# A change to a kernel

A Trainium2 kernel in Tile. Each change is traced through the code before it is run; then its result is given, and at the end why.

## The inputs

From the reference program:

~~~python
kernel_name = 'mk_gnn_preln_d1_gnn_r8_1a4c0d'
_drawn_inputs = setup_inputs
def setup_inputs(seed: int=0):
    np.random.seed(seed)
    _w = jnp.asarray
    def _rec_inputs():
        import jax
        import jax.numpy as jnp
        _gk = jax.random.key(seed)
        x = -0.0005121 + 1.001 * jax.random.normal(jax.random.fold_in(_gk, 1), (6250, 64), jnp.float32)
        _s = jax.random.randint(jax.random.fold_in(_gk, 2), (100000,), 0, 6250, jnp.int32)
        _d = jax.random.randint(jax.random.fold_in(_gk, 3), (100000,), 0, 6250, jnp.int32)
        _loop = jnp.arange(6250, dtype=jnp.int32)
        src = jnp.concatenate([_s, _d, _loop])
        dst = jnp.concatenate([_d, _s, _loop])
        _o = jnp.argsort(dst, stable=True)
        src = src[_o]
        dst = dst[_o]
        edge_attr_64 = -8.16379e-05 + 0.999858 * jax.random.normal(jax.random.fold_in(_gk, 12), (206250, 64), jnp.float32)
        return (x, src, dst, edge_attr_64)
    x, src, dst, edge_attr_64 = _rec_inputs()
    def _L0_gnn_setup():
        import jax, jax.numpy as jnp
        import numpy as np
        N_NODES = 6250
        N_EDGES = 200000
        HID = 64
        key = jax.random.key(seed)
        ks = jax.random.split(key, 8)
        node_feat = jax.random.normal(ks[0], (N_NODES, HID), dtype=jnp.float32)
        edge_feat = jax.random.normal(ks[1], (N_EDGES, HID), dtype=jnp.float32)
        src = jax.random.randint(ks[2], (N_EDGES,), 0, N_NODES, dtype=jnp.int32)
        dst = jax.random.randint(ks[3], (N_EDGES,), 0, N_NODES, dtype=jnp.int32)
        s1 = 1.0 / np.sqrt(HID)
        s2 = 1.0 / np.sqrt(2 * HID)
        W1 = jax.random.uniform(ks[4], (HID, 2 * HID), jnp.float32, -s1, s1)
        b1 = jax.random.uniform(ks[5], (2 * HID,), jnp.float32, -s1, s1)
        W2 = jax.random.uniform(ks[6], (2 * HID, HID), jnp.float32, -s2, s2)
        b2 = jax.random.uniform(ks[7], (HID,), jnp.float32, -s2, s2)
        return {'node_feat': node_feat, 'edge_feat': edge_feat, 'src': src, 'dst': dst, 'W1': W1, 'b1': b1, 'W2': W2, 'b2': b2}
    _L0_gnn_all = _L0_gnn_setup()
    _L0_gnn_in = {k: v for k, v in _L0_gnn_all.items() if k in ('W1', 'b1', 'W2', 'b2')}
    del _L0_gnn_all
    return {'x': x, 'src': src, 'dst': dst, 'edge_attr_64': edge_attr_64, 'L0_gnn_W1': _L0_gnn_in['W1'], 'L0_gnn_b1': _L0_gnn_in['b1'], 'L0_gnn_W2': _L0_gnn_in['W2'], 'L0_gnn_b2': _L0_gnn_in['b2']}
def setup_inputs(seed=0):
    import zlib
    import numpy as np
    out = dict(_drawn_inputs(seed))
    spreads = {}
    factors = {'L0_gnn_b1': 7.07, 'L0_gnn_b2': 3.761}
    for name, (base, spread) in spreads.items():
        noise = np.random.default_rng([zlib.crc32(name.encode()), seed]).standard_normal(out[name].shape)
        drawn = base * np.exp(spread * noise) if base else spread * noise
        out[name] = jnp.asarray(drawn.astype(out[name].dtype))
    for name, factor in factors.items():
        out[name] = (out[name] * factor).astype(out[name].dtype)
    return out
~~~

## The kernel

This version passes the check below. Parts that the changes do not touch are left out, as marked.

~~~python
import struct
from contextlib import ExitStack
import concourse.bass as bass
import concourse.tile as tile
from concourse import mybir
from concourse.bass import ds
from concourse.masks import make_identity
from concourse._compat import with_exitstack
F32 = mybir.dt.float32
BF16 = mybir.dt.bfloat16
I32 = mybir.dt.int32
I16 = mybir.dt.int16
U8 = mybir.dt.uint8
F8 = mybir.dt.float8e5
F32R = mybir.dt.float32r
AF = mybir.ActivationFunctionType
OP = mybir.AluOpType
AX = mybir.AxisListType
PSUM = bass.MemoryType.PSUM
P = 128
N = 6250
E = 206250
D = 64
HID = 128
EPS = 1e-5
NP = 126
J = 8
G = -(-E // (P * J))
GN = 256
GB = 2
W = 42
CN = 42
JQ = 4
JP = 3
CT = JQ * JP
CE = CT * P
CQ = JP * P
QS = (0, 9, 20, 24)
WQ = 18
QP = 32
assert WQ <= QP and JQ * QP == 128 and QS[-1] + WQ == CN
WR = 64
WR_BITS = 6
ACOLS = N + W + WR
GP = 20
GA = G - GP
EA = GA * P * J
JL = 4
assert (E - (G - 1) * P * J) <= P * JL and J % JL == 0
HI = 49
LO_BITS = 7
DST_BITS = 13
V = 3
SLOTS = 127
NX = 14
BT = 84
BN = V * BT
NW = 23
SB = 3
ST = 6
STEPS = BT // ST
FRESH = 8
SC = ST * V
TURNS = (13, 8, 3)
TURN = ((0, "k"), (1, "0"), (2, "1"), (2, "v"), (3, "p"))
SPLITS = (10, 15, 17)
CLEARS = (61, 47, 33, 19, 18)
# ... lines 68 to 83 stand in the diff
WPC = 64
TILES = (NW - 1) * BT + BTL
NWIN = TILES - NX
NS = NWIN * V
IC = -(-NWIN // P)
PC = -(-IC // 2)
FAR = 16383
NC = NS // CN
CV = CN // V
assert NC * CN == NS and BN % CN == 0 and CV * V == CN and NX == CV
RC = P // JQ
NT = -(-NC // RC)
L1 = 256
NR = GN * P * J // L1 // P
Q1 = 64
QA = Q1 + P
assert Q1 % 32 == 0 and Q1 + 96 <= GA < QA
DUMP = N + 2
A8 = 8
WS = 4
WL = 2
WE = 4
MARK = 0x4300
DIGIT_BITS = 0x4200
ONE = 0x3c
TOP = 0x60
HOTS = 3
ROWS = 3
EB = 36
HT = 18
R = 7 * EB
assert EB % HT == 0 and HT % ST == 0 and 32 * WS == P and 32 * WL >= HI and STEPS % 2 == 0 and FRESH % 2 == 0
HEAD_US = 1.7
STEP_US = 1.04
GATHER_US = 2.0
WORDS_US = 1.7
LAND_US = 4.0
NEED_P = N - 31 * GP - 6
OPENING_US = 8.0
def four_bytes(byte):
    return struct.unpack("<f", bytes([byte] * 4))[0]
@with_exitstack
def gnn_kernel(ctx: ExitStack, tc: tile.TileContext, x, src_t, dst_t, dst_g, edge, w1, b1, w2, b2, out):
    nc = tc.nc
    start = [b * BN - (NX * V if b > SB else 0) for b in range(NW)] + [NS]
    while start[-1] < N:
        start.append(min(start[-1] + BN, N))
    NB = len(start) - 1
    pairs = [(start[b + 1] - start[b]) // 2 for b in range(NB)]
    assert max(pairs) == NP and 2 * sum(pairs) == N
    def nodes(b):
        return start[b + 1] - start[b]
    def columns_of_block(b):
        return BN if b < NW - 1 else BTL * V
    def block_of(n):
        b = min(n // STEPS, NW - 1)
        return b, n - b * STEPS
    consts = ctx.enter_context(tc.tile_pool(name="consts", bufs=1))
    dram = ctx.enter_context(tc.tile_pool(name="dram", bufs=1, space=bass.MemoryType.DRAM))
    ps = ctx.enter_context(tc.tile_pool(name="ps", bufs=2, space=PSUM))
    work = ctx.enter_context(tc.tile_pool(name="work", bufs=2))
    small = ctx.enter_context(tc.tile_pool(name="small", bufs=1))
    table = dram.tile([HI * P, D], F32, name="table")
    packed = dram.tile([QA * P * J, 1], I32, name="packed")
    packed_1 = dram.tile([(Q1 + 1) * P * J, 1], I32, name="packed_1")
    agg = consts.tile([P, ACOLS], F32, name="sums")
    h2 = consts.tile([P, HI, 2 * D], F32R, name="h2")
    kq = consts.tile([P, 2, R, 2, 2], BF16, name="kq")
    kv = consts.tile([P, R, 2, 2], BF16, name="kv")
    hotb = consts.tile([P, HOTS, HT, (WS + WL) * A8], I32, name="hotb")
    late = ctx.enter_context(tc.tile_pool(name="late", bufs=1))
    pools = [tc.tile_pool(name=n, bufs=1, reuse_waits="tile") for n in ("lists", "other")]
    pr = pools[0].__enter__()
    order = tc.manual_schedule()
    order.__enter__()
    firsts_i = small.tile([P, NR], I32, name="firsts_i")
    nc.sync.dma_start(firsts_i.unsqueeze(2), dst_g.rearrange("q h (r k) -> q (h r) k", k=L1)[:, :, 0:1])
    src = pr.tile([P, GA * J], I32, name="src")
    dstn = pr.tile([P, 2, P * J], I32, name="dstn")
    dst_rows = dst_g.rearrange("q h k -> (q h) k")
# ... lines 164 to 179 left out
    starts = small.tile([1, NT * RC], F32, name="starts")
# ... lines 181 to 213 left out
    for k, of in enumerate((1.0 - W, 0.5, WQ - 0.5)):
        nc.gpsimd.memset(edge_w[:, k:k + 1], of)
    needed = small.tile([1, GP], F32, name="needed")
    nc.gpsimd.iota(needed, pattern=[[31, GP]], base=NEED_P, channel_multiplier=0,
                   allow_small_or_imprecise_dtypes=True)
# ... lines 219 to 275 left out
    pf = ps.tile([P, IC], F32, tag="po", name="pf", bufs=1)
# ... lines 277 to 302 left out
        at = rows_at + i * L1 if i < 11 else squares_at + (i - 11) * L1
# ... lines 304 to 314 left out
    rel = consts.tile([P, NT * RC, JQ, JP], BF16, name="rel")
# ... lines 316 to 320 left out
    cols = small.tile([P, NT + 1], F32, name="cols")
    cols_i = small.tile([P, NT], I32, name="cols_i")
# ... lines 323 to 330 left out
    def chunk_rows(c0, c1):
        px = known.pop(("s", c0))
# ... lines 333 to 342 left out
    def chunk_columns(t0, t1, tag="po", bufs=1):
        px = ps.tile([P, NT + 1], F32, tag=tag, name="pcols", bufs=bufs)
        quarters = known.pop(("q", t0))
        rows = [(t, quarters[:, (t - t0) * RC:(t - t0 + 1) * RC, :]) for t in range(t0, t1)]
        if t0 == 0:
            rows.append((NT, row_n))
        for t, of in rows:
            nc.tensor.matmul(px[:, t:t + 1], of.rearrange("o c q -> o (c q)"), ones[0:1, 0:1], start=True, stop=True)
        known["t", t0] = px
    def chunk_index(t0, t1):
        px = known.pop(("t", t0))
        nc.vector.tensor_copy(cols_i[:, t0:t1], px[:, t0:t1])
        nc.vector.tensor_scalar(cols[:, t0:t1], px[:, t0:t1], -float(CN), float(CN * EA), op0=OP.mult, op1=OP.add)
        if t0 == 0:
            nc.vector.tensor_copy(cols[:, NT:], px[:, NT:])
# ... lines 358 to 362 left out
    def chunk_nodes(t):
        dst = dsts.pop(t)
        relq = dst.bitcast(F32)
        nc.vector.tensor_scalar(relq, dst, cols[:, NT:], float(CN * RC * t), op0=OP.subtract, op1=OP.subtract)
        nc.vector.scalar_tensor_tensor(relq, iota_q, cols[:, t:t + 1], relq, op0=OP.subtract, op1=OP.max)
        known["n", t] = relq
    def chunk_turn(t):
        relq = known.pop(("n", t)).rearrange("r (p k) -> r k p", k=JP)
        pt = ps.tile([P, JP, P], F32, tag="po", name="pdst", bufs=1)
# ... lines 372 to 378 left out
    for b in range(NW):
# ... lines 380 to 383 left out
    of_block = [[u for u, unit in enumerate(units) if unit[0] == b] for b in range(NW)]
# ... lines 385 to 395 left out
            feats[u][k] = work.tile([P, CT, D], F32, name="feat", bufs=FEATS)
# ... lines 397 to 410 left out
    def chunk_sum(u, c):
        _, _, n, i = units[u]
        at = (i * GB + c) * D
        for k in range(JP):
            for q in range(JQ):
                j = q * JP + k
                nc.tensor.matmul(bank[q * QP:q * QP + WQ, at:at + D], hot_of[u][:, c, j, :], feats[u][c][:, j, :],
                                 start=(k == 0), stop=(k == JP - 1))
        for k in range(c, c + 1 if c < n - 1 else GB):
            load_chunk(u + FEATS // GB, k)
    def take_sums(b):
        n = sum(units[u][2] for u in of_block[b]) * D
# ... lines 423 to 434 left out
    def chunk_place(u):
# ... lines 436 to 446 left out
    def add_sums():
        for g, pa in to_add:
            done_at[g] = max(made)
            to = agg[:, ds(bases.pop(g), W)]
# ... lines 451 to 458 left out
    def sum_group(g, tiles):
        b = g % GB
        pa = bank[:, 512 - GB * W:].rearrange("p (b w) -> p b w", b=GB)[:, b, :]
        hot = hot_g.pop(g)
# ... lines 463 to 468 left out
        to_add.append((g, sum_p))
# ... lines 470 to 489 left out
    def norm_var(k):
        h0, h1 = thirds[k]
        nc.vector.tensor_reduce(var[:, h0:h1], squares.pop(k), AX.X, OP.add)
# ... lines 493 to 508 left out
        at = squares_at + 4 * L1 + h0 * D
# ... lines 510 to 513 left out
    def split_lower(k):
        h0, h1 = thirds[k]
        nc.vector.tensor_tensor(h2[:, h0:h1, D:], xh[:, h0:h1], uppers.pop(k), op=OP.subtract)
# ... lines 517 to 560 left out
        part, of = slice(e * P * JL // J, (e + 1) * P * JL // J), slice((G - 1) * J + e * JL, (G - 1) * J + (e + 1) * JL)
# ... lines 562 to 579 left out
    def unpack(i0, n, p, base, checked):
        words = words_of.pop(i0)[:p, :n]
# ... lines 582 to 620 left out
    def turn_values(i, p):
        code = unpacked.pop(i)
        pw = ps.tile([P, 512], F32, tag="po", name="pw", bufs=1)[:, :2 * P].rearrange("s (i k) -> s i k", k=2)
# ... lines 624 to 632 left out
    def key_copies(i, q, cols):
        pk = turned["k", i] if q == 0 else turned.pop(("k", i))
        for a, n, at in in_ring(cols):
# ... lines 636 to 639 left out
    def value_powers(i, cols):
        pw = turned.pop(("v", i))
        for a, n, at in in_ring(cols):
# ... lines 643 to 667 left out
        pn = ps.tile([P, IC], F32, tag="po", name="pnext", bufs=1)
# ... lines 669 to 671 left out
    def second_flags():
        ends, pn = flags["ends"], flags.pop("next")
# ... lines 674 to 678 left out
        prk = ps.tile([P, IC], F32, tag="po", name="prk", bufs=1)
# ... lines 680 to 684 left out
    def second_picks():
        flag, ends, prk = flags["flag"], flags["ends"], flags.pop("rank")
        fl = small.tile([P, 4, IC], F32, name="fl")
        rank, one = fl[:, 0, :], fl[:, 1, :]
        of = fl[:, 2:4, :].rearrange("p a i -> p i a")
# ... lines 690 to 698 left out
        pick, of, one = flags["pick"], flags["of"], flags["one"]
        pxn = ps.tile([P, 2 + NX], F32, tag="po", name="pxn", bufs=1)
# ... lines 701 to 706 left out
    def second_found():
        px, pn = flags.pop("found")
# ... lines 709 to 713 left out
    def second_fetch():
        queue.insert(0, (WORDS_US / 2, lambda: fetch_words(2 * PC, 1, NX, [flags.pop("i")[:, :]])))
# ... lines 716 to 720 left out
        over = ps.tile([P, 512], F32, tag="po", name="over", bufs=1)[:, :GP * J]
# ... lines 722 to 727 left out
        over = ps.tile([P, 512], F32, tag="po", name="over", bufs=1)[:, :m]
# ... lines 729 to 736 left out
        pb = ps.tile([P, 3], F32, tag="po", name="pb", bufs=1)
# ... lines 738 to 740 left out
    def limits_found():
        pb = known.pop("b")
# ... lines 743 to 754 left out
        at = work.tile([P, EB, 2, A8], BF16, name="at", bufs=1)
        of = work.tile([P, EB, 2, WE], BF16, name="of", bufs=1)
# ... lines 757 to 769 left out
        at, of = codes[j * HT // EB]
# ... lines 771 to 778 left out
    def count(n):
# ... lines 780 to 787 left out
        of = pc.bitcast(U8).rearrange("p (m h k) -> p h m k", h=WPC, k=4)
        for u, v, c in ring_runs(b, s * SC, s * SC + m * V):
            to = ring[:, :, c:c + v - u].rearrange("p h (m k) -> p h m k", k=V)
            u, v = u // V - s * ST, v // V - s * ST
            ends = (0, FIRST, own) if b < NW - 1 and s == STEPS - 2 else (0, own)
            for h, z in zip(ends, ends[1:]):
# ... lines 794 to 802 left out
    after = consts.tile([P, HI * D], F32, tag="x", name="after")
    XB = 4
    spare = {}
    at = [0]
# ... lines 807 to 810 left out
    kept = [(b, min(b + XB, NW), b // XB % 2) for b in range(0, NW, XB)] + [(NW, NB, 2)]
    xs = [cut(n * 2 * D)[:NP].rearrange("p (b k d) -> p b k d", b=n, k=2) for n in (XB, XB, NB - NW)]
# ... lines 813 to 817 left out
    hids.append(spare["by_node"][:, :BN])
    hots_p = [cut(J * W) for _ in range(GB)]
    hids.append(hots_p[0][:, :BN])
    spare["hotp"] = [a.rearrange("p (j w) -> p j w", j=J) for a in hots_p]
    SECONDS = [(SB + 1) * STEPS + FRESH + 1 + 4 * k for k in range(-(-NX // 2))]
    def add_products(b):
        pv = pvs.pop(b)
# ... lines 825 to 843 left out
        b0, b1, slot = kept[g]
        assert all(b in stored for k in range(g) if kept[k][2] == slot for b in range(*kept[k][:2]))
# ... lines 846 to 856 left out
        b0, b1, slot = kept[g]
# ... lines 858 to 864 left out
    def mlp_hidden(b, k=0):
        n = start[b + 1] - start[b]
        made[b >= NW] = start[b + 1]
# ... lines 868 to 873 left out
        po = ps.tile([P, 2, D], F32, tag="pc" if k else "po", name="po", bufs=2 if k else 1)
# ... lines 875 to 877 left out
    def mlp_add(b):
        assert b in biased
        y = xs_of[b][:pairs[b]]
        nc.vector.tensor_tensor(y, outs.pop(b)[:pairs[b]], y, op=OP.add)
# ... lines 882 to 894 left out
    def fetch_h(g):
        if g not in parts_of:
            load_h(g)
        for j in range(tiles_of(g)):
            queue.append((GATHER_US, lambda j=j: gather(
                parts_of[g][:, j, :], table[:, :], src_p[:, (g - GA) * J + j:(g - GA) * J + j + 1], OP.add)))
        queue.append((0.0, lambda: fetched.setdefault(g, pool[0])))
    fetched = {}
    def pool_until(us):
        while queue and pool[0] <= us:
            cost, f = queue.pop(0)
            pool[0] += cost
            f()
    def features_h(g):
        read_bases(g, 1)
        sum_group(g, parts_of.pop(g))
        if g + ROWS < G:
            fetch_h(g + ROWS)
    fetch_pair(0)
    for i in range(4, 11):
        fetch_row(i)
    seek(2, 2)
    norm_var(0)
    for i in range(11, IC):
        fetch_row(i)
    src_turn(1)
    norm_var(1)
    firstp = small.tile([1, GP], F32, name="firstp")
    nc.vector.tensor_copy(firstp, firstp_i[:, GA % 2:])
    pe = ps.tile([P, GP], F32, tag="po", name="pe", bufs=1)
    nc.tensor.matmul(pe, ones[0:1, :], firstp, start=True, stop=True)
    seek(4, 2)
    set_by_scalar(fixed[:, :, :WS * A8], four_bytes(ONE))
    seek(6, 1)
    nc.scalar.activation(row2, pe, AF.Copy)
    src_copy(1)
    for f in unpack_pair(0):
        f()
    turn(0, P, columns(0))
    place(2, 5)
    chunk_starts(0, 2 * RC, "pc", 2)
    norm_mean(2)
    norm_center(2)
    src_merge(1)
    everything = packed.rearrange("(q k) o -> q (k o)", k=P * J)
    nc.sync.dma_start(everything[Q1:], dstn[:, 1])
    nc.sync.dma_start(everything[:Q1], dstn[:Q1, 0])
    for g in range(GA, GA + 2):
        load_h(g)
    encode(0)
    rows_of_tiles(0)
    pools[0].__exit__(None, None, None)
    ring = ctx.enter_context(pools[1]).tile([P, HI, (STEPS + FRESH) * SC], F32R, name="ring")
    norm_var(2)
    seek(7, 4)
    norm_root()
    chunk_rows(0, 2 * RC)
    chunk_quarters(0, 2)
    chunk_columns(0, 2, "pc", 2)
    chunk_index(0, 2)
    fetch_dst(0)
    fetch_dst(1)
    fetch_pair(2)
    seek(11, 2)
    norm_scale()
    for k in range(3):
        norm_h(k)
    src_hi = late.tile([P, GP * J], I32, tag="part", name="src_hi")
    table_rows(src_p, src_hi)
    load(0)
    for g in range(GA + 2, GA + ROWS):
        load_h(g)
    load(1)
    load(2)
    before = {
        2: [lambda: [fetch_h(g) for g in range(GA, GA + ROWS)], lambda: seek(13, 2)],
        5: [lambda: chunk_nodes(0)],
        6: [lambda: chunk_turn(0)],
        8: [lambda: place(7, 8)],
        18: [find_groups],
        87: [lambda: chunk_starts(2 * RC, NC)],
        89: [lambda: chunk_rows(2 * RC, NC)],
        90: [lambda: chunk_quarters(2, NT)],
        93: [lambda: chunk_columns(2, NT)],
        95: [lambda: chunk_index(2, NT)],
        100: [lambda: outside(0), lambda: outside(1)],
        (NW - 1) * STEPS + 2: [limits],
        (NW - 1) * STEPS + 4: [limits_found],
    }
    for k, n in enumerate(CLEARS):
        before.setdefault(n, []).append(lambda k=k: clear(k, len(CLEARS)))
    for n in range(2 * RP):
        before.setdefault(106 + 14 * n, []).append(lambda n=n: inside_rel(n))
    for k in range(3):
        before.setdefault(SPLITS[k], []).append(lambda k=k: split_upper(k))
        before.setdefault(SPLITS[k] + 1, []).append(lambda k=k: split_lower(k))
    for n, f in zip(SECOND, (second_ends, second_flags, second_ranks, second_picks, second_words, second_found, second_fetch)):
        before.setdefault(n, []).append(f)
    def deadline(c):
        return c // EB * EB // ST - EB // ST + AHEAD - 1
    turns = {}
    tops = {}
    def encoded(n):
        return ((n - AHEAD) * ST // EB + 2) * EB
    def unpack_later(n, f):
        fs = []
        before.setdefault(n, []).append(lambda: fs.extend(f()))
        for k in range(4):
            before.setdefault(n + k, []).append(lambda k=k: fs[k]())
    def turn_later(n, i, p, cols):
        for k, f in TURN:
            (turns if f in "kv" else tops).setdefault(n + k, []).append(
                {"k": lambda: turn_keys(i, p), "v": lambda: turn_values(i, p), "0": lambda: key_copies(i, 0, cols),
                 "1": lambda: key_copies(i, 1, cols), "p": lambda: value_powers(i, cols)}[f])
    for i in range(1, IC):
        c0, c1 = columns(i)[0][2], columns(i)[-1][2] + columns(i)[-1][1] - columns(i)[-1][0]
        n = min((n for n in range(deadline(c0) + 1 - TURN[-1][0]) if n % STEPS in (TURNS if i > 2 else (4 * i - 2,)) and c1 - R <= encoded(n)),
                key=lambda n: (i > 2 and TURNS.index(n % STEPS), -n))
        if i > 1 and i % 2 == 0:
            ahead = 9 if i > 2 else 4
            before.setdefault(max(n - 16 - ahead, 3), []).append(lambda i=i: i > 2 and queue.insert(
                0, (WORDS_US * 2, lambda: fetch_pair(i))))
            unpack_later(n - ahead, lambda i=i: unpack_pair(i))
        assert n <= (NW - 1) * STEPS + 7
        turn_later(n, i, P, columns(i))
    n = 27
    assert n + TURN[-1][0] <= deadline(SX)
    unpack_later(n - 4, lambda: unpack(2 * PC, 1, NX, second_b, NX))
    turn_later(n, 2 * PC, NX, [(0, NX, SX)])
    for t in range(1, NT):
        n = 78 + 14 * t
        before.setdefault(n, []).append(lambda t=t: t > 1 and queue.insert(0, (GATHER_US, lambda: fetch_dst(t))))
        n = 49 if t == 1 else 87 + 14 * t
        before.setdefault(n, []).append(lambda t=t: chunk_nodes(t))
        before.setdefault(n + 3, []).append(lambda t=t: chunk_turn(t))
    def clock(n):
        return n * HEAD_US if n < STEPS else STEPS * HEAD_US + (n - STEPS) * STEP_US
    for g in range(len(kept)):
        n = 40 + 4 * g if g < 2 else 94 if kept[g][2] == 2 else XB * g * STEPS + 10
        before.setdefault(n, []).append(lambda g=g: residual(g))
        before.setdefault(min(n + 12, NSTEP - 1), []).append(lambda g=g: add_b2(g))
# ... lines 1036 to 1041 stand in the diff
        for k, f in zip((0, late, late + 1, late + 2), (mlp_hidden, mlp_product, mlp_add, mlp_store)):
# ... lines 1043 to 1056 stand in the diff
        def f():
            add_sums()
            for m in range(NW + 1, NB):
                if (start[m + 1] + 30) * (E / N) <= upto * P * J and m not in queued:
                    queued.add(m)
                    ready.append(m)
        at_step(n, f)
    assert len(PART) == FRESH + 1
    for n in range(NSTEP):
        b, s = block_of(n)
        for f in tops.get(n, []) + before.get(n, []):
            f()
        if n % 2:
            count(n)
        if n % (HT // ST) == 0:
# ... lines 1072 to 1077 stand in the diff
            add_products(b - 1)
            if b - 1 > SB:
                ready.append(b - 1)
        if n in SECONDS:
            k = SECONDS.index(n)
            add_seconds(2 * k)
            if 2 * k + 2 >= NX:
                ready[:0] = range(SB + 1)
        if s in LAYERS and ready:
            mlp(ready.pop(0), n, LAYERS[s])
        for f in later.pop(n, []) + turns.pop(n, []):
            f()
        if n >= 3:
            if s in (GROUPS if b < NW - 1 else LAST_GROUPS) and h_next < G and fetched.get(h_next, 1e9) + LAND_US <= clock(n + 2):
                group_hot(h_next)
                at_step(n + 2, features_h, h_next)
                h_next += 1
                add_later(n + 5)
            if n == 3:
                pool[0] = clock(n - 1) + OPENING_US
            pool_until(clock(n) + LAND_US)
    pool_until(2 * NSTEP * STEP_US)
    for n in sorted(later):
        for f in later[n]:
            f()
    add_sums()
    b = NW - 1
    take_sums(b)
    ends = [m for m in range(NW + 1, NB) if m not in queued and
            (start[m + 1] + 30) * (E / N) <= h_next * P * J] + ready
    queued.update(ends)
    ends = sorted(ends + [m for m in range(NW, NB) if m not in queued])
    queued.update(ends)
    rest = range(h_next, G)
    for g in rest[:GB]:
        group_hot(g)
    def last_group(g):
        add_sums()
        if g >= h_next + GB:
            group_hot(g)
        features_h(g)
    early = len([m for m in ends if m < NW])
    assert all(m < NW for m in ends[:early])
    placed = [(lambda: [chunk_place(u) for u in of_block[b]], 0)]
    pieces = []
    for m in ends[:early]:
        pieces += [(lambda m=m: mlp_hidden(m, 0), 4)] + placed + [
            (lambda m=m: mlp_product(m, 0), 2), (lambda m=m: [mlp_add(m), mlp_store(m)], 0)]
        placed = []
    pieces += placed + [(lambda g=g: last_group(g), 3) for g in rest] + [(add_sums, 3)]
    for k, m in enumerate(ends[early:], 1):
        pieces += [(lambda k=k, m=m: mlp_hidden(m, k % 3), 8), (lambda k=k, m=m: mlp_product(m, k % 3), 0),
                   (lambda m=m: [mlp_add(m), mlp_store(m)], 0)]
    whole, done, past = max(HI, sum(n for _, n in pieces)), 0, 0
    for f, n in pieces:
        f()
        past += n
        products(b, done, HI * past // whole)
        done = HI * past // whole
    products(b, done, HI)
    add_products(b)
    k = (len(ends) - early + 1) % 3
    mlp_hidden(b, k)
    mlp_product(b, k)
    mlp_add(b)
    mlp_store(b)
    for g in range(GA, G):
        assert done_at[g] <= 31 * (g - GA) + NEED_P, (g, done_at[g], 31 * (g - GA) + NEED_P)
    order.__exit__(None, None, None)
    odd = nc.values_load(odd_i, min_val=0, max_val=4)
    with tc.If(odd > 0):
        nc.vector.memset(agg, 0.0)
        firsts_of = hotb[:, 0].rearrange("p i w -> p (i w)")[:, :G].bitcast(F32)
        bases_of = hotb[0:1, 1].rearrange("p i w -> p (i w)")[:, :G]
        top = small.tile([P, 2, 2], F32, name="top")
        dst4 = [work.tile([P, P * J // 2], I32, tag="feat", bufs=FEATS, name="dst4") for _ in range(4)]
        for k in range(4):
            nc.sync.dma_start(dst4[k], dst_g[:, k // 2, k % 2 * (P * J // 2):(k % 2 + 1) * (P * J // 2)])
        wides = [work.tile([1, G], dt, tag="hotf", name="wides") for dt in (F32, I32)]
        for which in (OP.min, OP.max):
# ... lines 1158 to 1163 left out
            pe2 = ps.tile([P, GN], F32, tag="po", name="pe2", bufs=1)
# ... lines 1165 to 1195 left out
                pr2 = ps.tile([D, WR], F32, tag="po", name="pr2", bufs=1)
# ... lines 1197 to 1208 left out
def kernel(x, src, dst, edge_attr_64, L0_gnn_W1, L0_gnn_b1, L0_gnn_W2, L0_gnn_b2):
# ... lines 1210 to 1233 left out
    args = [nc.dram_tensor(f"in_{k}", a.shape, mybir.dt.from_np(a.dtype), kind="ExternalInput").ap()
            for k, a in arrays.items()]
    args.append(nc.dram_tensor("out_y", (N, D), F32, kind="ExternalOutput").ap())
# ... lines 1237 to 1240 left out
~~~

## The check

Each version is built for the chip and then run in the instruction-level simulator with its race detector on. The run must end, and the outputs must be finite and agree with the reference within bounds. A version can fail by a data race, a semaphore race, a deadlock, NaN or inf, wrong values, a read of memory that it has not written, or a refusal by the build. The simulator fills memory that was never written with NaN and refuses most reads of bytes that still belong to an earlier tile. Tile gives a tile its slot at its first write; tiles of one tag take their slots in the order in which the code first writes them, while other ready work may be reordered; a deadlock over slots is found when the kernel is built.

## Change 1, to the kernel above

~~~diff
--- before.py
+++ after.py
@@ -68,16 +68,17 @@
 SECOND = (9, 10, 11, 12, 13, 14, 15)
 FIRST = 12
 PART = (0, 0, 12, 12, 24, 24, 36, 36, HI)
-CHUNKS = ((9, 9), (11, 11), (13, 13))
+EARLY_CHUNKS = ((9, 9), (11, 11), (13, 13))
+CHUNKS = ((7, 9), (9, 11), (13, 15))
 FEATS = 6
 FIRST_CHUNKS = ((9, 9), (11, 11), (13, 13))
 LAST_CHUNKS = ((5, 5), (9, 9))
-HOT_AT = (3, 6, 10)
-TAKE = (4, 0)
-PLACE = (6, 3)
-GROUPS = (1, 3)
+HOT_AT = (3, 5, 10)
+TAKE = (4, 0, 2)
+PLACE = (6, 3, 5)
+GROUPS = (1, 7)
 LAST_GROUPS = (1, 5)
-LAYERS = {11: 2, 5: 2}
+LAYERS = {11: 2, 7: 2}
 BY_VECTOR = 24
 BTL = 56
 PAIR = 2 * ST
@@ -1036,6 +1037,7 @@
     ready = []
     queued = set()
     later = {}
+    soon = {}
     def at_step(step, f, *a):
         later.setdefault(step, []).append(lambda: f(*a))
     def mlp(m, n, late):
@@ -1043,14 +1045,18 @@
             at_step(n + k, f, m)
     for b in range(NW):
         n = b * STEPS
-        for u, at_c, at_h in zip(of_block[b], FIRST_CHUNKS if b == 0 else CHUNKS if b < NW - 1 else LAST_CHUNKS, HOT_AT):
+        for u, at_c, at_h in zip(of_block[b], FIRST_CHUNKS if b == 0 else EARLY_CHUNKS if b == 1 else CHUNKS if b < NW - 1 else LAST_CHUNKS, HOT_AT):
             at_step(n + (at_c[0] - 2 if b == 0 else at_h), chunk_hot, u)
             for c in range(units[u][2]):
-                at_step(n + at_c[c], chunk_sum, u, c)
+                k = at_c[c]
+                when = later
+                if 1 < b < NW - 1:
+                    when = soon if k in (7, STEPS + 1) else turns if (k, c) == (9, 0) else later
+                when.setdefault(n + k, []).append(lambda u=u, c=c: chunk_sum(u, c))
         if b < NW - 1:
-            at_step(n + STEPS + TAKE[b > 0], take_sums, b)
+            at_step(n + STEPS + TAKE[min(b, 2)], take_sums, b)
             for u in of_block[b]:
-                at_step(n + STEPS + PLACE[b > 0], chunk_place, u)
+                at_step(n + STEPS + PLACE[min(b, 2)], chunk_place, u)
     h_next = GA
     def add_later(n):
         upto = h_next
@@ -1072,6 +1078,8 @@
             rows_of_tiles(n // (HT // ST) + 1)
         if n % (EB // ST) == AHEAD and n // (EB // ST) * EB + EB < TILES:
             encode(n // (EB // ST) + 1)
+        for f in soon.pop(n, []):
+            f()
         if b and 1 <= s < FRESH:
             products(b - 1, PART[s], PART[s + 1])
         if b and s == FRESH:
~~~

### Trace

1. The diff, hunk by hunk.
 - Constants: `CHUNKS` becomes `((7, 9), (9, 11), (13, 15))`. `EARLY_CHUNKS` keeps the old triple. `HOT_AT` moves the second hot tile from 6 to 5. `TAKE` and `PLACE` gain third entries, 2 and 5. `GROUPS` is `(1, 7)`. `LAYERS` is `{11: 2, 7: 2}`. These touch the PSUM tile `bank`, the hot and "feat" slots, and PSUM tag "po" through the MLP.
 - `soon = {}`: a new Python dict.
 - The scheduling loop: chunk sums go to `soon`, `turns` or `later`; take and place are indexed by `min(b, 2)`.
 - The main loop: `soon.pop(n, [])` runs before `products`.

2. Order of the chunk sums. STEPS = 84 // 6 = 14.
 - Block 2 starts at n = 28. u0 c0 runs at 35 (`soon`). At 37, u0 c1 is in `later` and u1 c0 in `turns`, and `later.pop(n, []) + turns.pop(n, [])` keeps that order. u1 c1 runs at 39, u2 c0 at 41 and u2 c1 at 43 (`soon`).
 - The order is thus u0c0, u0c1, u1c0, u1c1, u2c0, u2c1, the old one, so `load_chunk(u + FEATS // GB, k)` is called in the old order.
 - Block 3 has 210 nodes, because later starts drop by NX * V = 42. That is five chunks, so some unit has n = 1, and `range(c, ... GB)` loads both successors.
 - Block 21's final sum is at 294 + 15 = 309, below the last step 317, so no `soon` entry is stranded.

3. Can a sum be overwritten before it is taken, or taken early?
 - Block 2: the last sum is at 43, `take_sums` at 28 + 14 + 2 = 44, and block 3's first sum at 49. The place is at 47.
 - Block 1: the last sum is at 14 + 13 = 27, the take at 28 and the place at 31. Block 2 first writes at 35.
 - Block 21: sum 309, take 310; the last block's first sum is at 308 + 5 = 313.
 - Closed by those numbers.

4. Accumulation bits in `bank`. `sum_group` shares the bank at columns 428 and up, and chunk sums use at most 6 * 64 = 384 columns. The Trainium skill's PSUM page says that a first matmul clears bits, not data, for the bank and quadrants written. `start=(k == 0), stop=(k == JP - 1)` opens and closes each group inside one `chunk_sum` call, one group at a time per quadrant. Splitting a unit's two chunks across steps leaves no group open. Closed.

5. Hot tiles. Hots are written at 3, 5 and 10, and their last reads are at 9, 11 and 15. Counting live tiles: at 5 there are u0 and u1. At 10, u0 was last read at 9, so there are u1 and u2. At 17 (next u0), u1 ended at 11. At 19, u2 ended at 15. There are never more than two, and the old 3, 6, 10 against 9, 11, 13 already needed two. In the last block u0 sums at 5, appended before u1's hot at 5. Closed.

6. Groups. `GROUPS = (1, 7)` puts `features_h` at 3 and 9 and the adds at 6 and 12. A group's sum columns alternate by `g % GB`, and each add comes before the next group's `features_h`. Closed as far as the printed lines go; the body of `add_sums` is partly left out.

7. The MLP now starts at s = 7. `mlp` places hidden, product, add and store at n, n + 2, n + 3 and n + 4. `mlp_product` with k = 0 takes `tag="po"`, `bufs=1`, and `mlp_add` reads it through `outs.pop(b)`. So "po" is occupied from 9 (`later`) to 10 (`later`), where it was 7 to 8. Which other "po" tile is alive there?
 - `turn_values` of a turn at n % 14 = 8 writes "po" at 10 in `turns`, after the add in `later`, and `value_powers` reads at 11. This fits.
 - Turns at 3 and 13 hold "po" from 5 to 6 and from 1 to 2. This fits.
 - `chunk_turn` for t = 2, 3, 4 is at 87 + 14t + 3 = 118, 132, 146, which is s = 6. This does not fall in the window.
 - `limits` to `limits_found` is 310 to 312, s = 2 to 4. The MLP at 305 adds at 308, and the next starts at 315. This fits.
 - `93: [lambda: chunk_columns(2, NT)]` and `95: [lambda: chunk_index(2, NT)]` remain. 93 = 84 + 9, so s = 9. `chunk_columns` with default arguments takes `tag="po", bufs=1`, and its tile `pcols` is held in `known["t", t0]` until `chunk_index` reads it at 95.

8. Is an MLP really started at n = 91?
 - SECONDS is 65 + 4k for k = 0 to 6, ending at 89. There 2 * 6 + 2 = 14 >= NX, so `ready[:0] = range(SB + 1)` puts blocks 0 to 3 into `ready`.
 - Block 4 entered at 78 and left at 81 (s = 11).
 - n = 89 is s = 5, no longer in LAYERS. At 91, s = 7, and `if s in LAYERS and ready` holds, so `mlp(0, 91, 2)` sets product 93, add 94, store 95.
 - Formerly block 0 started at 89, with product 91 and add 92. The slot was free at 93, and the next MLP at 95 came to its product at 97.

9. The order around 93, by the main loop:
 - n = 93, `before`: PE writes `px[:, t:t + 1]` for t = 2, 3, 4 in the single "po" slot.
 - n = 93, `later`: `mlp_product(0)` takes a second "po" tile. Its first write must wait until `pcols` is released.
 - n = 94, `later`: `nc.vector.tensor_tensor(y, outs.pop(b)[:pairs[b]], y, op=OP.add)` on VectorE waits for that product.
 - n = 95, `before`: `nc.vector.tensor_copy(cols_i[:, t0:t1], px[:, t0:t1])` and the following `tensor_scalar` on VectorE are the last readers of `pcols`.

 The product needs the release of `pcols`. That needs the VectorE reads of step 95, which stand behind the add of step 94, which needs the product. The Trainium skill's tensor-engine page gives VectorE a strict FIFO queue, so the later read cannot pass the waiting add.

10. Could reordering break the cycle? All of this lies between `order = tc.manual_schedule()` with `order.__enter__()` and `order.__exit__`, so the written order should be the queue order. Only a scheduler free to lift `chunk_index` above `mlp_add` would escape, and nothing printed shows one. The matmul lines of `mlp_product` are left out, but its tile's tag and its reader are printed.

11. The tail. The last block's MLP at 315 has its product at 317, and its add and store at 318 and 319 run in `for n in sorted(later)`. That order is sound.

12. Weighing. Chunk sums, takes, hot tiles and group adds keep their order. The moved MLP at 91 meets the `pcols` tile, alive from 93 to 95, in a one-slot PSUM tag, and closes a cycle between PE and VectorE. This follows from constants and happens on every run in written order. The forecast is a deadlock over the "po" slot, found at the build.

Verdict before the run: it deadlocks (chance of passing: 5 in 100).

### Result

The version deadlocked.

~~~text
DeadlockException: Deadlock detected!
Tile po_2826 (needed by I-2827, InstMatmult from kernel.py::877) is waiting for a slot of tag 'po' (without tag= or offset=, a tile's tag is its name) of pool 'ps' (bufs=1); all of that tag's slots are held by pcols_2792.
Tile feat_2846 (needed by I-2847, InstDMACopy from kernel.py::398) is waiting for a slot of tag 'feat' (without tag= or offset=, a tile's tag is its name) of pool 'work' (bufs=6); all of that tag's slots are held by feat_2467, feat_2514, feat_2554, feat_2591, feat_2764, feat_2824.
If the tiles on a line above must be live at the same time, raise bufs= for their tag or give some of them another tag.
  line 1245, in kernel: with tile.TileContext(nc) as tc:
~~~

## Trying a fix

Trace steps 7 to 9 found this fault. `po_2826`, written by the matmul at `kernel.py::877`, is the product tile of step 93; `pcols_2792` holds the only "po" slot until `chunk_index` at 95, behind the add of 94. The six "feat" tiles likely wait on chunk sums queued behind that product.

~~~diff
--- before.py
+++ after.py
@@ -978,5 +978,5 @@
         90: [lambda: chunk_quarters(2, NT)],
         93: [lambda: chunk_columns(2, NT)],
-        95: [lambda: chunk_index(2, NT)],
+        94: [lambda: chunk_index(2, NT)],
         100: [lambda: outside(0), lambda: outside(1)],
         (NW - 1) * STEPS + 2: [limits],
~~~

At step 94 the `before` list runs ahead of `later`, so both VectorE readers of `pcols` now precede `mlp_add(0)`. They need only the matmuls of step 93; the product then gets the slot, and the add follows. `cols_i` is ready well before the fetch at 106. TensorE still holds the product until those reads. The new risk is a left-out VectorE operation between them that needs a later matmul, or another one-slot conflict hidden so far; neither shows in the printed lines. Chance of passing: 85 in 100.

The patched version passed the check.

The run confirms that the reads at 94 end the circular wait and that no second deadlock or race was hidden behind it; this holds for the check, as the patched version was not run on a chip. The patch cures the fault; it moves only the two reads, ahead of the VectorE work that step 94 writes after them. It keeps every line of the change and gives up no part of it; the product still waits for the `pcols` reads.

## Why change 1 failed

Where the written order is kept, as under `manual_schedule`, a one-slot tag is safe only if no instruction written before the last read of its tile, on the reader's in-order queue, needs the tag's next tile, directly or through other waits. The rule follows from the slot's release and the written order that `manual_schedule` keeps on VectorE. Before the change, the MLP started at 89, so its product at 91 and add at 92 were both written before `chunk_columns` at 93.

On a chip. The build stops while the instructions are being ordered, so no program exists and nothing reaches a chip.

The trace in hindsight. The forecast was right, and steps 7 to 9 decided it.

Step 7's list of "po" tiles is incomplete. It counts the values of each turn, from `(2, "v")` to `(3, "p")`. But it passes over the two `over` tiles, which are printed with tag "po" while the functions around them are left out, and the calls of `outside` at 100 and of `inside_rel` from 106 on. That none of these conflicts with the moved MLP rests on the passing run, not on the trace.

Step 10 rested on the written order being kept under `manual_schedule`; the deadlock settles that doubt. Step 6 rested on a partly omitted `add_sums`. The patched version keeps the new chunk, take, hot and group steps and passes, which supports the closings of steps 2 to 6 in the simulator.

To carry over. When a step table moves a stage that takes a one-slot PSUM tag, list every other tile of that tag with its first-write and last-read step, one-off entries included, and check that no allocation falls between them while a consumer on the same in-order engine is written before that last read.
